# A change to a kernel

A Trainium2 kernel in Tile for eight cores. Each change is traced through the code before it is run; then its result is given, and at the end why.

## The inputs

From the reference program:

~~~python
kernel_name = 'mk_conv_seq_d2_conv_nchw64_1021e3'
~~~

The reference program's inputs, by name, type and shape, before any split over the cores:

~~~text
x: bfloat16 [16, 64, 64, 64]
L0_conv_conv_w1: bfloat16 [64, 64, 3, 3]
L0_conv_conv_b1: bfloat16 [64]
L0_conv_conv_w2: bfloat16 [64, 64, 3, 3]
L0_conv_conv_b2: bfloat16 [64]
L0_conv_in_proj_w: bfloat16 [64, 256]
L0_conv_conv1d_w: bfloat16 [128, 1, 4]
L0_conv_conv1d_b: bfloat16 [128]
L0_conv_x_proj_w: bfloat16 [128, 36]
L0_conv_dt_proj_w: bfloat16 [4, 128]
L0_conv_dt_proj_b: bfloat16 [128]
L0_conv_A_log: bfloat16 [128, 16]
L0_conv_D: bfloat16 [128]
L0_conv_out_proj_w: bfloat16 [128, 64]
L1_conv_w_cam: bfloat16 [64, 64]
L1_conv_w_q: bfloat16 [32, 64]
L1_conv_w_k: bfloat16 [32, 64]
L1_conv_w_v: bfloat16 [64, 64]
L1_conv_w_bn: bfloat16 [64, 128]
~~~

## The kernel

This version passes the check below.

~~~python
import concourse.bass as bass
import concourse.tile as tile
from concourse import mybir
from concourse.masks import make_identity
F32 = mybir.dt.float32
I32 = mybir.dt.int32
BF = mybir.dt.bfloat16
AF = mybir.ActivationFunctionType
ALU = mybir.AluOpType
AX = mybir.AxisListType
T = 1024
CHUNKS = (((0, 1024), (1024, 1024), (2048, 1024), (3072, 1024)),
          ((0, 1024), (1024, 1024), (2048, 1024), (3072, 512), (3584, 512)))
NS = 16
PIECES = ((0, 4), (4, 7), (7, 8))
def input_shard_spec():
    return {"x": (("core_a", "core_b", "hbm"), None, None, None)}
def kernel(tc, ins, outs):
    nc = tc.nc
    out = outs[0]
    with tc.sbuf_pool(name="sb", bufs=1) as sb, tc.psum_pool(name="ps", bufs=1) as ps:
        K(tc, nc, ins, out, sb, ps).run()
class Im:
    pass
class InOrder:
    def __init__(self, tc, eng):
        self.tc, self.eng = tc, eng
    def __getattr__(self, name):
        f = getattr(self.eng, name)
        def g(*a, **k):
            return self.tc.keep_in_program_order(f(*a, **k))
        return g
class Engines:
    def __init__(self, tc, nc):
        self.dram_tensor = nc.dram_tensor
        for e in ("tensor", "vector", "scalar", "gpsimd", "sync"):
            setattr(self, e, InOrder(tc, getattr(nc, e)))
class K:
    def __init__(self, tc, nc, ins, out, sb, ps):
        self.tc, self.nc, self.ins, self.out, self.sb, self.ps = tc, Engines(tc, nc), ins, out, sb, ps
        self.raw = nc
        self.pw = {k[8:]: v for k, v in ins.items() if k.startswith("L0_conv_")}
        self.aw = {k[8:]: v for k, v in ins.items() if k.startswith("L1_conv_")}
        self.n = 0
    def t(self, shape, dt, tag, bufs=1):
        self.n += 1
        return (self.scan if tag in ("da", "dl", "db", "h", "br", "cr") else self.sb).tile(shape, dt, name=f"{tag}_{self.n}", tag=tag, bufs=bufs)
    def big(self):
        self.n += 1
        return self.ps.tile([128, 1024], F32, name=f"big_{self.n}", tag="big", bufs=2)
    def yb(self):
        self.n += 1
        return self.ps.tile([128, 1024], F32, name=f"y_{self.n}", tag="y", bufs=1)
    def mm(self, shape=(128, 512), dt=F32):
        self.n += 1
        tag = "av" if self.swap else "m"
        return self.ps.tile(list(shape), dt, name=f"m_{self.n}", tag=tag, bufs=1)
    def av(self):
        self.n += 1
        if self.late and self.mp is not None:
            self.job_evac()
        self.swap = self.late and not self.swap
        for f in self.pend.pop(self.swap, []):
            f()
        tag = "m" if self.swap else "av"
        return self.ps.tile([128, 512], F32, name=f"av_{self.n}", tag=tag, bufs=1)
    def job(self, pe, evac, eng="v", first=True):
        self.mq[0 if first else 1].append((pe, evac, eng))
    def job_evac(self, eng="va"):
        if self.mp is not None and self.mp[2] in eng:
            ev, x, _ = self.mp
            self.mp = None
            ev(x)
            return True
        return False
    def job_start(self):
        if self.mp is None:
            for q in self.mq:
                if q:
                    pe, ev, e = q.pop(0)
                    self.mp = (ev, pe(), e)
                    return
    def later(self, d, f):
        assert d > 0
        self.misc.setdefault(self.hs + d, []).append(f)
    def run_misc(self):
        for f in self.misc.pop(self.hs, []):
            f()
        self.job_evac()
    def run(self):
        self.misc, self.hs = {}, 0
        scan_pool = self.tc.sbuf_pool(name="scan", bufs=1)
        self.scan = scan_pool.__enter__()
        self.hold, self.inflight, self.block = False, 0, False
        self.tail, self.sends, self.swap, self.late = False, [], False, False
        self.pend = {}
        self.mq, self.mp = ([], []), None
        self.groups, self.units, self.cur_av, self.acc_ev = [], [], None, None
        self.t_dve = self.t_act = 0.0
        z = self.t([128, 512], BF, "P", 3)
        nc0 = self.nc
        nc0.vector.memset(z[:], 0.0)
        pz = self.yb()
        def warm(n):
            for _ in range(n):
                nc0.tensor.matmul(pz[:, 0:512], z[:, 0:128], z[:], start=True, stop=True)
        warm(7)
        self.weights()
        self.conv_alloc()
        self.conv_weights(1, lambda: warm(2))
        self.conv1(0, 16, True)
        self.conv1(16, 17, True)
        self.conv_weights(2, lambda: None)
        self.scan_weights()
        warm(4)
        self.conv2(0, 16, True)
        warm(5)
        im = self.im = [self.setup_image(0), self.setup_image(1)]
        self.pre([(im[0], 0)], [], True)
        steps = [(i, c, k) for i in range(2) for c in range(len(CHUNKS[i])) for k in range(NS // 2)]
        N = len(steps)
        def at(st, f):
            self.misc.setdefault(2 * st, []).append(f)
        at(-3, lambda: self.conv1(17, 33))
        at(-2, self.attn_weights)
        at(0, lambda: self.conv2(16, 32))
        at(2, lambda: self.pre([(im[0], 1)], [(im[0], 0), (im[0], 1)]))
        at(3, lambda: self.conv1(33, 49))
        at(5, lambda: self.conv2(32, 48))
        at(7, lambda: self.pre([(im[0], 2), (im[1], 2)], [(im[0], 2), (im[1], 2)]))
        at(9, lambda: self.conv1(49, 64))
        at(12, lambda: self.conv2(48, 64))
        at(15, lambda: self.pre([(im[0], 3), (im[1], 3)], [(im[0], 3), (im[1], 3)]))
        at(23, lambda: self.pre([(im[1], 0), (im[1], 1)], [(im[1], 0), (im[1], 1)]))
        self.S = {}
        for s in range(-3, N + 2):
            if s + 3 < N:
                i, c, k = steps[s + 3]
                self.loads(s + 3, im[i], c, k)
            if 0 <= s + 2 < N:
                self.da(s + 2)
            for m in range(2):
                self.hs = 2 * s + m
                if 0 <= s < N:
                    self.scan1(s, m)
                if m == 0:
                    self.dbu_ahead(s, N)
                self.run_misc()
                if 0 <= s < N:
                    f = self.S[s].n / T
                    self.fill((3.0 if s < 46 else 3.8) * f, 1.04 * f)
                self.job_start()
                while self.sends:
                    self.sends.pop(0)()
            if 0 <= s < N:
                self.hc(s)
            if 2 <= s <= N + 1:
                self.sums(s - 2)
                i, c, k = steps[s - 2]
                if k == NS // 2 - 1:
                    self.later(2, lambda i=i, c=c: self.post(im[i], c))
        scan_pool.__exit__(None, None, None)
        recv_pool = self.tc.sbuf_pool(name="recv", bufs=1)
        self.recv = recv_pool.__enter__()
        self.tail, self.late, self.nb = True, True, 0
        while self.misc or self.work() or self.mp or any(self.mq):
            self.hs += 1
            self.run_misc()
            if self.work():
                self.unit()
            self.job_start()
            while self.sends:
                self.sends.pop(0)()
        recv_pool.__exit__(None, None, None)
    def fill(self, dve, act):
        self.t_dve += dve
        self.t_act += act
        while self.work() and not self.block and self.t_act + 0.9 <= self.t_dve:
            self.unit()
            self.t_act += 0.9
            if not self.job_evac("a"):
                self.job_start()
        if not self.work():
            self.t_act = max(self.t_act, self.t_dve)
    def weights(self):
        nc, t, pw, aw = self.nc, self.t, self.pw, self.aw
        self.xin = t([128, 64, 64], BF, "vT", 2)
        xf = self.ins["x"].rearrange("b c h w -> (b c) h w")
        self.wb, self.cw, self.cb, self.cbs = [], [], [], []
        for k in (1, 2):
            wb = t([128, 128, 9], BF, "h", 4)
            nc.vector.memset(wb[0:64, 64:128, :], 0.0)
            nc.vector.memset(wb[64:128, 0:64, :], 0.0)
            b0 = t([128, 1], BF, f"cb{k}b")
            self.wb.append((wb, b0))
        def conv_dma(k):
            wb, b0 = self.wb[k - 1]
            for im in range(2):
                (nc.scalar, nc.sync)[im].dma_start(
                    out=wb[64 * im:64 * im + 64, 64 * im:64 * im + 64, :].rearrange("p a b -> p (a b)"),
                    in_=pw[f"conv_w{k}"].rearrange("o i a b -> o (i a b)"))
            for im in range(2):
                nc.scalar.dma_start(out=b0[64 * im:64 * im + 64, :], in_=pw[f"conv_b{k}"][:].unsqueeze(1))
        conv_dma(1)
        nc.sync.dma_start(out=self.xin[:, 0:18, :], in_=xf[:, 0:18, :])
        conv_dma(2)
        D = self.D = {}
        def load(name, shape):
            if name not in D:
                D[name] = t(shape, BF, *{"c1": ("fw", 2), "wj": ("res", 2)}.get(name, (name,)))
            return nc.sync.dma_start
        for im in range(2):
            load("win", [128, 256])(out=D["win"][64 * im:64 * im + 64, :], in_=pw["in_proj_w"][:, :])
        load("xp", [128, 36])(out=D["xp"][:], in_=pw["x_proj_w"][:, :])
        load("dtw", [4, 128])(out=D["dtw"][:], in_=pw["dt_proj_w"][:, :])
        load("c1", [128, 128, 4])(out=D["c1"][:].rearrange("p d j -> p (d j)"),
             in_=pw["conv1d_w"].rearrange("d a j -> (d a j)").unsqueeze(0).broadcast_to([128, 512]))
        for name in ("conv1d_b", "dt_proj_b", "D"):
            load(name, [128, 1])(out=D[name][:], in_=pw[name][:].unsqueeze(1))
        alv = pw["A_log"].rearrange("(g d) n -> n d g", d=8)
        for n in range(NS):
            load("al", [128, NS])(out=D["al"][8 * n:8 * n + 8, :], in_=alv[n])
        for r0, r1 in ((18, 34), (34, 64)):
            nc.sync.dma_start(out=self.xin[:, r0:r1, :], in_=xf[:, r0:r1, :])
        load("wq", [32, 64])(out=D["wq"][:], in_=aw["w_q"][:, :])
        load("wk", [32, 64])(out=D["wk"][:], in_=aw["w_k"][:, :])
        load("wcam", [64, 64])(out=D["wcam"][:], in_=aw["w_cam"][:, :])
        load("wbn", [64, 128])(out=D["wbn"][:], in_=aw["w_bn"][:, :])
        load("wv", [128, 64])(out=D["wv"][64:128, :], in_=aw["w_v"][:, :])
        for im in range(2):
            load("wo", [128, 2, 64])(out=D["wo"][:, im, :], in_=pw["out_proj_w"][:, :])
        self.wo = D["wo"]
        idf = t([128, 128], F32, "idf")
        make_identity(self.raw, idf[:])
        idb = t([128, 128], BF, "idb")
        nc.vector.tensor_copy(idb[:], idf[:])
        self.idf, self.idb = idf, idb
    def conv_weights(self, k, between):
        nc, t = self.nc, self.t
        wb, b0 = self.wb[k - 1]
        wt = t([128, 9, 128], BF, f"cwt{k}")
        for n0, n1, tag in ((0, 5, "m"), (5, 9, "av")):
            p = self.ps.tile([128, 5, 128], BF, name=f"cwp{k}{n0}", tag=tag, bufs=1)
            for j in range(n0, n1):
                self.nc.tensor.transpose(p[:, j - n0, :], wb[:, :, j], self.idb[:])
            nc.vector.tensor_copy(wt[:, n0:n1, :], p[:, 0:n1 - n0, :])
        self.cw.append(wt)
        between()
        b1 = t([128, 1], F32, f"cb{k}f")
        nc.vector.tensor_copy(b1[:], b0[:])
        b2 = t([128, 1], F32, f"cb{k}s")
        nc.vector.tensor_scalar(b2[:], b1[:], 0.01, None, ALU.mult)
        self.cbs.append(b2)
        self.cb.append(b1)
    def scan_weights(self):
        nc, t, D = self.nc, self.t, self.D
        idf, idb = self.idf, self.idb
        self.win, self.xp = D["win"], D["xp"]
        p = self.mm((4, 128), BF)
        nc.tensor.transpose(p[:], self.xp[:, 0:4], idb[:])
        xpT = t([4, 128], BF, "xpT")
        nc.vector.tensor_copy(xpT[:], p[:])
        p = self.mm((128, 128))
        nc.tensor.matmul(p[:], xpT[:], D["dtw"][:], start=True, stop=True)
        self.wdt = t([128, 128], BF, "wdt")
        nc.vector.tensor_copy(self.wdt[:], p[:])
        wj = t([128, 4, 128], BF, "res", 2)
        for j in range(4):
            nc.vector.tensor_tensor(wj[:, j, :], self.win[:, 0:128], D["c1"][:, :, j], ALU.mult)
        self.wj = wj
        def vec(key):
            b1 = t([128, 1], F32, key + "f")
            nc.vector.tensor_copy(b1[:], D[key][:])
            return b1
        self.c1b = vec("conv1d_b")
        self.dtb = vec("dt_proj_b")
        Dv = vec("D")
        self.diagD = t([128, 128], BF, "diagD")
        nc.vector.tensor_scalar(self.diagD[:], idf[:], Dv[:], None, ALU.mult)
        i8 = t([128, 8], F32, "i8")
        nc.vector.tensor_reduce(i8[:], idf[:].rearrange("p (n d) -> p d n", d=8), axis=AX.X, op=ALU.add)
        self.sel = t([128, 4, 32], BF, "sel")
        nc.vector.memset(self.sel[:], 0.0)
        for r in range(4):
            nc.vector.tensor_copy(self.sel[:, r, 8 * r:8 * r + 8], i8[:])
        alf = t([128, NS], F32, "alf")
        nc.vector.tensor_scalar(alf[:], D["al"][:], 85.0, None, ALU.min)
        ae = t([128, NS], F32, "ae")
        nc.scalar.activation(ae[:], alf[:], AF.Exp)
        self.A = t([128, NS], F32, "A")
        nc.vector.tensor_scalar(self.A[:], ae[:], -1.0, None, ALU.mult)
    def attn_weights(self):
        nc, t, D = self.nc, self.t, self.D
        idf, idb = self.idf, self.idb
        self.gT = t([64, 2, 64], BF, "gT")
        self.gb = t([64, 128], F32, "gb")
        self.wvc = t([64, 128], BF, "wvc")
        self.wbnT = t([128, 64], BF, "wbnT")
        ga = t([64, 64], F32, "gabs")
        g1 = t([64, 1], F32, "g1")
        def mm(shape, dt, f):
            def pe():
                p = self.mm(shape, dt)
                f(p)
                return p
            return pe
        def evac_g(p):
            nc.vector.tensor_copy(self.gT[:, 0, :], p[:])
            nc.vector.tensor_copy(self.gT[:, 1, :], p[:])
            nc.scalar.activation(ga[:], p[:], AF.Abs, accum_out=g1[:])
        def evac_b(p):
            g2 = t([64, 1], F32, "g2")
            nc.vector.tensor_reduce(g2[:], p[:], axis=AX.X, op=ALU.add)
            g3 = t([64, 1], F32, "g3")
            nc.vector.tensor_scalar(g3[:], g1[:], g2[:], 0.5, ALU.add, ALU.mult)
            nc.vector.tensor_copy(self.gb[:], g3[:].to_broadcast([64, 128]))
        self.job(mm((64, 64), F32, lambda p: nc.tensor.matmul(p[:], D["wq"][:], D["wk"][:], start=True, stop=True)), evac_g)
        self.job(mm((64, 64), BF, lambda p: nc.tensor.transpose(p[:], D["wcam"][:], idb[0:64, 0:64])),
                 lambda p: nc.vector.tensor_copy(self.wvc[:, 64:128], p[:]))
        self.job(mm((64, 64), F32, lambda p: nc.tensor.transpose(p[:], ga[:], idf[0:64, 0:64])), evac_b)
        self.job(mm((128, 64), BF, lambda p: nc.tensor.transpose(p[:], D["wbn"][:], idb[0:64, 0:64])),
                 lambda p: nc.vector.tensor_copy(self.wbnT[:], p[:]))
        self.job(mm((64, 64), F32, lambda p: nc.tensor.matmul(p[:], D["wv"][64:128, :], self.wbnT[64:128, :], start=True,
                                                              stop=True)),
                 lambda p: nc.vector.tensor_copy(self.wvc[:, 0:64], p[:]))
    def conv_alloc(self):
        self.y1 = self.t([128, 64, 64], BF, "vT", 2)
        self.y2 = self.t([128, 64, 64], BF, "xk", 2)
    def conv1(self, r0, r1, first=False):
        self.conv(self.xin, self.y1, 0, r0, r1, first)
    def conv2(self, r0, r1, first=False):
        self.conv(self.y1, self.y2, 1, r0, r1, first)
    def conv(self, src, dst, k, row0, row1, first):
        nc, t = self.nc, self.t
        taps = [(1, 1)] + [(a, b) for a in range(3) for b in range(3) if (a, b) != (1, 1)]
        self.flush()
        self.block = True
        p = self.big()
        for r0 in range(row0, row1, 8):
            r1 = min(r0 + 8, row1)
            off = 64 * (r0 - row0)
            po = p[:, off:off + 64 * (r1 - r0)].rearrange("p (r w) -> p r w", w=64)
            for q, (dy, dx) in enumerate(taps):
                lo = max(r0, 1 - dy)
                hi = min(r1, 65 - dy)
                wl, wh = max(0, 1 - dx), min(64, 65 - dx)
                self.nc.tensor.matmul(
                    po[:, lo - r0:hi - r0, wl:wh], self.cw[k][:, dy * 3 + dx, :],
                    src[:, lo + dy - 1:hi + dy - 1, wl + dx - 1:wh + dx - 1],
                    start=(q == 0), stop=(q == 8))
        if first:
            self.conv_evac(dst, k, row0, row1, p, first)
        else:
            self.later(1, lambda: self.conv_evac(dst, k, row0, row1, p, first))
    def conv_evac(self, dst, k, row0, row1, p, first):
        nc = self.nc
        self.block = False
        x = p[:, 0:64 * (row1 - row0)]
        y = dst[:, row0:row1, :].rearrange("p r w -> p (r w)")
        if first:
            lo = self.t([128, T], F32, "qp", 2)
            n = 64 * (row1 - row0)
            nc.scalar.activation(lo[:, 0:n], x, AF.Identity, bias=self.cbs[k][:], scale=0.01)
            nc.vector.scalar_tensor_tensor(y, x, self.cb[k][:], lo[:, 0:n], ALU.add, ALU.max)
        else:
            nc.scalar.activation(y, x, AF.Identity, bias=self.cb[k][:])
            def leak():
                z = self.t([128, T], BF, "P", 3)[:, 0:64 * (row1 - row0)]
                nc.vector.tensor_scalar(z, y, 0.01, None, ALU.mult)
                nc.vector.tensor_tensor(y, y, z, ALU.max)
            self.later(2, leak)
            self.t_act += 1.0
    def setup_image(self, i):
        t = self.t
        im = Im()
        im.i = i
        im.u, im.zs, im.dr, im.acc = {}, {}, {}, {}
        im.xk = None
        im.carry = t([128, NS], BF, "carry", 2)
        im.xm = im.res = im.mc = None
        im.done, im.stored, im.piece = [], [], {}
        im.mine = self.nc.dram_tensor(f"mine_{i}", [64, 4096], BF)
        return im
    def pre(self, us_of, zs_of, first=False):
        nc, t = self.nc, self.t
        H = (slice(0, 512), slice(512, 1024))
        us = {}
        self.flush()
        def store(im, name, c, src, rows, eng=nc.scalar):
            d = nc.dram_tensor(f"{name}_{im.i}_{c}", [rows, T], BF)
            im.dr.setdefault(c, {})[name] = d
            if first:
                eng.dma_start(out=d[:, :], in_=src)
            else:
                self.later(2, lambda: nc.sync.dma_start(out=d[:, :], in_=src))
        def project(group, w, taps):
            ps = [self.big() for _ in group]
            for q in range(2):
                for n, j in enumerate(taps):
                    for (im, c), p in zip(group, ps):
                        pt = slice(64 * im.i, 64 * im.i + 64)
                        y = self.y2[pt].rearrange("p r w -> p (r w)")
                        s0 = c * T + 512 * q
                        sh = 3 - j
                        lo = max(s0, sh)
                        nc.tensor.matmul(p[:, 512 * q + lo - s0:512 * q + 512], w(pt, j), y[:, lo - sh:s0 + 512 - sh],
                                         start=(n == 0), stop=(n == len(taps) - 1))
            return ps
        pu = project(us_of, lambda pt, j: self.wj[pt, j, :], (3, 2, 1, 0))
        def rest():
            for (im, c), p in zip(us_of, pu):
                us[im.i, c] = t([128, T], BF, "u", 2)
                nc.scalar.activation(us[im.i, c][:], p[:], AF.Silu, bias=self.c1b[:])
            for (im, c), p in zip(zs_of, project(zs_of, lambda pt, j: self.win[pt, 128:256], (3,))):
                z = t([128, T], BF, "zs", 2)
                nc.scalar.activation(z[:], p[:], AF.Silu)
                store(im, "zs", c, z[:], 128)
            for im, c in us_of:
                u = us[im.i, c]
                de = t([128, T], BF, "de", 2)
                p = self.big()
                for q in range(2):
                    nc.tensor.matmul(p[:, H[q]], self.wdt[:], u[:, H[q]], start=True, stop=True)
                nc.scalar.activation(de[:], p[:], AF.Softplus, bias=self.dtb[:])
                store(im, "de", c, de[:], 128)
                du = t([128, T], BF, "du", 2)
                eng = nc.vector if first else nc.gpsimd
                eng.tensor_tensor(du[:], de[:], u[:], ALU.mult)
                store(im, "du", c, du[:], 128, nc.sync)
            bcs = t([64, T], BF, "bcs", 2)
            p = self.big()
            for q in range(2):
                for n, (im, c) in enumerate(us_of):
                    nc.tensor.matmul(p[32 * n:32 * n + 32, H[q]], self.xp[:, 4:36], us[im.i, c][:, H[q]], start=True,
                                     stop=True, tile_position=(0, 32 * n))
            m = 32 * len(us_of)
            nc.scalar.activation(bcs[0:m, :], p[0:m, :], AF.Copy)
            for n, (im, c) in enumerate(us_of):
                store(im, "bc", c, bcs[32 * n:32 * n + 32, :], 32)
                store(im, "u", c, us[im.i, c][:], 128)
            self.t_act += 2 * len(us_of) + len(zs_of) + 0.9 + 3.9
            self.block = False
        if first:
            rest()
        else:
            self.block = True
            self.later(1, rest)
    def loads(self, s, im, c, k):
        nc, t = self.nc, self.t
        o = Im()
        self.S[s] = o
        t0, n = CHUNKS[im.i][c]
        o.im, o.c, o.k, o.n = im, c, k, n
        dr = im.dr[t0 // T]
        ts = slice(t0 % T, t0 % T + n)
        de, du, bc = dr["de"], dr["du"], dr["bc"]
        if k == 2:
            im.u[c] = t([128, T], BF, "ul", 2)
            nc.sync.dma_start(out=im.u[c][:, 0:n], in_=dr["u"][:, ts])
        if k == 7:
            im.zs[c] = t([128, T], BF, "zl", 2)
            nc.sync.dma_start(out=im.zs[c][:, 0:n], in_=dr["zs"][:, ts])
        dev = de[:, ts].rearrange("(j r d) t -> r d j t", r=4, d=8)
        duv = du[:, ts].rearrange("(j r d) t -> r d j t", r=4, d=8)
        r, jj = k // 2, k % 2
        o.dl = t([128, 2, T], BF, "dl", 3)
        o.db = t([128, 2, T], BF, "db", 4)
        for tile_, view in ((o.dl, dev), (o.db, duv)):
            for m in range(2):
                nc.sync.dma_start(out=tile_[:, m, 0:n],
                                  in_=view[r][:, 2 * jj + m, :].unsqueeze(0).broadcast_to([16, 8, n]))
            if k == 0 and tile_ is o.dl:
                im.br = t([128, T], BF, "br", 2)
                nc.sync.dma_start(out=im.br[:, 0:n], in_=bc[0:16, ts].unsqueeze(1).broadcast_to([16, 8, n]))
        if k == 0:
            im.cr = t([128, T], BF, "cr", 2)
            nc.sync.dma_start(out=im.cr[:, 0:n], in_=bc[16:32, ts].unsqueeze(1).broadcast_to([16, 8, n]))
        o.br, o.cr = im.br, im.cr
    def dbu_ahead(self, s, N):
        for d in (1, 2):
            if 0 <= s + d < N and (d == 2) == ((s + d) % 4 == 3):
                self.dbu(s + d)
    def dbu(self, s):
        o = self.S[s]
        n = o.n
        eng = self.nc.gpsimd if s % 4 == 3 else self.nc.vector
        eng.tensor_tensor(o.db[:, :, 0:n], o.db[:, :, 0:n], o.br[:, 0:n].unsqueeze(1).to_broadcast([128, 2, n]),
                          ALU.mult)
    def da(self, s):
        o = self.S[s]
        o.da = []
        for m in range(2):
            g = 4 * (2 * (o.k % 2) + m) + o.k // 2
            d = self.t([128, T], F32, "da", 6)
            self.nc.scalar.activation(d[:, 0:o.n], o.dl[:, m, 0:o.n], AF.Exp, scale=self.A[:, g:g + 1])
            o.da.append(d)
    def scan1(self, s, m):
        nc = self.nc
        o = self.S[s]
        if m == 0:
            o.h = self.t([128, 2, T], BF, "h", 4)
        g = 2 * o.k + m
        init = 0.0 if o.c == 0 else o.im.carry[:, g:g + 1]
        nc.vector.tensor_tensor_scan(o.h[:, m, 0:o.n], o.da[m][:, 0:o.n], o.db[:, m, 0:o.n], init, ALU.mult, ALU.add)
    def hc(self, s):
        nc = self.nc
        o = self.S[s]
        n = o.n
        if o.c < len(CHUNKS[o.im.i]) - 1:
            nc.gpsimd.tensor_copy(o.im.carry[:, 2 * o.k:2 * o.k + 2].unsqueeze(2), o.h[:, :, n - 1:n])
        nc.gpsimd.tensor_tensor(o.h[:, :, 0:n], o.h[:, :, 0:n], o.cr[:, 0:n].unsqueeze(1).to_broadcast([128, 2, n]),
                                ALU.mult)
    def sums(self, s):
        nc = self.nc
        o = self.S.pop(s)
        im, c = o.im, o.c
        r, jj = o.k // 2, o.k % 2
        if o.k == 0:
            im.py = self.yb()
            for q in range(o.n // 512):
                nc.tensor.matmul(im.py[:, 512 * q:512 * q + 512], self.diagD[:], im.u[c][:, 512 * q:512 * q + 512],
                                 start=True, stop=False)
        for q in range(o.n // 512):
            for m in range(2):
                j = 2 * jj + m
                nc.tensor.matmul(im.py[32 * j:32 * j + 32, 512 * q:512 * q + 512], self.sel[:, r, :],
                                 o.h[:, m, 512 * q:512 * q + 512], start=False, stop=(r == 3),
                                 tile_position=(0, 32 * j))
    def post(self, im, c):
        nc, t = self.nc, self.t
        t0, n = CHUNKS[im.i][c]
        nq = n // 512
        sl = slice(t0, t0 + n)
        H = (slice(0, 512), slice(512, 1024))
        eng = "a" if im.i == 0 else "v"
        yg = t([128, T], BF, "yg", 1)
        nc.vector.tensor_tensor(yg[:, 0:n], im.py[:, 0:n], im.zs[c][:, 0:n], ALU.mult)
        x1 = t([128, T], BF, "x1", 1)
        if im.xk is None:
            im.xk = t([128, 4096], BF, "xk", 2)
            im.qp = t([128, 4096], BF, "qp", 2)
            im.vT = t([128, 32, 192], BF, "vT", 2)
            nc.gpsimd.memset(im.vT[:, :, 64:128], 1.0)
        def out_proj(q):
            def pe():
                p = self.mm()
                self.nc.tensor.matmul(p[:], self.wo[:].rearrange("p a b -> p (a b)"), yg[:, H[q]], start=True, stop=True)
                return p
            def evac(p):
                self.evac(im, x1[:, H[q]], p[:])
                if q == nq - 1:
                    self.later(2 if im.i == 0 else 1, bound)
            self.job(pe, evac, eng)
        def bound():
            xm = t([64, 1], F32, "xm", 4)
            nc.vector.tensor_reduce(xm[:], x1[0:64, 0:n], axis=AX.X, op=ALU.max, apply_absolute_value=True)
            if im.xm is not None:
                xn = t([64, 1], F32, "xm", 4)
                nc.vector.tensor_tensor(xn[:], xm[:], im.xm[:], ALU.max)
                xm = xn
            im.xm = xm
            if c == 0:
                im.x1d = nc.dram_tensor(f"x1_{im.i}", [64, 4096], BF)
            nc.sync.dma_start(out=im.x1d[:, sl], in_=x1[0:64, 0:n])
            x2 = t([64, 1], F32, "x2", 2)
            nc.vector.tensor_tensor(x2[:], xm[:], xm[:], ALU.mult)
            def pe():
                p = self.mm((128, 1))
                self.nc.tensor.matmul(p[:], self.gb[:], x2[:], start=True, stop=True)
                return p
            def evac(p):
                s = t([128, 1], F32, "s", 2)
                nc.vector.tensor_scalar(s[:], p[:], 30.0, None, ALU.is_le)
                im.s = s
                nc.vector.tensor_scalar(im.xk[:, sl], x1[:, 0:n], s[:], None, ALU.mult)
                for q in range(nq):
                    qproj(q)
                for h in range(nq):
                    values(h)
                if t0 + n == 4096:
                    self.fallback(im)
            self.later(1, lambda: self.job(pe, evac))
        def qproj(q):
            def pe():
                p = self.mm()
                self.nc.tensor.matmul(p[:], self.gT[:].rearrange("p a b -> p (a b)"), x1[0:64, H[q]], start=True, stop=True)
                return p
            def evac(p):
                dst = im.qp[:, t0 + 512 * q:t0 + 512 * q + 512]
                if im.i == 0:
                    self.nc.scalar.activation(dst, p[:], AF.Copy, scale=im.s[:])
                    self.t_act += 0.5
                else:
                    nc.vector.tensor_scalar(dst, p[:], im.s[:], None, ALU.mult)
            self.job(pe, evac, eng)
        def values(h):
            m0 = t0 // 128 + 4 * h
            def pe():
                p = self.mm()
                for q in range(4):
                    m = m0 + q
                    self.nc.tensor.matmul(p[:, 128 * q:128 * q + 128], im.xk[0:64, 128 * m:128 * m + 128], self.wvc[:],
                             start=True, stop=True)
                return p
            def evac(p):
                dst = im.vT[:, m0:m0 + 4, :].rearrange("p a (b e) -> p a b e", b=3)[:, :, 0:3:2, :]
                self.evac(im, dst, p[:].rearrange("p (a b e) -> p a b e", a=4, b=2))
                if h == nq - 1:
                    self.extend(im, c)
            self.job(pe, evac, eng)
        for q in range(nq):
            out_proj(q)
    def evac(self, im, dst, src):
        if im.i == 0:
            self.nc.scalar.activation(dst, src, AF.Copy)
            self.t_act += 0.5
        else:
            self.nc.vector.tensor_copy(dst, src)
    def extend(self, im, c):
        t0, n = CHUNKS[im.i][c]
        k1 = (t0 + n) // 128
        pending = {g[1]: g for g in self.groups if g[0] is im}
        for qb in range(k1 // 4):
            if qb in pending:
                pending[qb][3] = k1
            else:
                self.groups.append([im, qb, 0 if qb >= t0 // 512 else t0 // 128, k1])
        if k1 == 32:
            self.groups.sort(key=lambda g: (g[0].i, g[1]) if g[0] is im else (g[0].i, 0))
    def work(self):
        return self.units or self.groups
    def peek(self, j):
        while len(self.units) <= j and self.groups:
            im, qb, m0, m1 = self.groups.pop(0)
            self.units += [[im, qb, m, m == m0, m == m1 - 2, None, (m - m0) // 2] for m in range(m0, m1, 2)]
        return self.units[j] if j < len(self.units) else None
    def energy(self, u):
        if u is None or u[5] is not None:
            return
        im, qb, m = u[0:3]
        if self.tail:
            self.nb += 1
        u[5] = p = self.yb() if self.tail and self.nb % 3 == 0 else self.big()
        self.inflight += 1
        for g in range(2):
            self.nc.tensor.matmul(p[:, 512 * g:512 * g + 512],
                                  im.xk[64 * g:64 * g + 64, 128 * (m + g):128 * (m + g) + 128],
                                  im.qp[64 * g:64 * g + 64, 512 * qb:512 * qb + 512], start=True, stop=True)
    def unit(self):
        nc, t = self.nc, self.t
        u = self.peek(0)
        im, qb, m, first, end, _, _ = u
        self.energy(u)
        if not self.hold:
            self.energy(self.peek(1))
        pt = t([128, 1024], BF, "P", 3)
        nc.scalar.activation(pt[:], u[5][:], AF.Exp)
        self.inflight -= 1
        if not self.hold:
            if not self.tail:
                if not end:
                    self.energy(self.peek(2))
            elif u[6] % 2 == 0:
                self.energy(self.peek(2))
                self.energy(self.peek(3))
        if self.acc_ev is not None:
            self.acc_ev()
            self.acc_ev = None
        if first:
            self.cur_av = self.av()
        po = self.cur_av
        for g in range(2):
            nc.tensor.matmul(po[:], im.vT[:, m + g, 0:128], pt[:, 512 * g:512 * g + 512],
                             start=(first and g == 0), stop=(end and g == 1))
        if end and not self.hold and not self.tail:
            self.energy(self.peek(2))
        self.units.pop(0)
        if end:
            def ev():
                a = t([128, 512], F32, "acc", 9)
                old = im.acc.get(qb)
                r = a[:].bitcast(BF)[:, 0:512] if m == 30 else a[:]
                def close():
                    im.acc[qb] = a
                    if m == 30:
                        im.done.append(qb)
                        if im.mc is not None:
                            self.finals(im)
                if late:
                    if old is None:
                        nc.vector.tensor_copy(r, po[:])
                    else:
                        nc.vector.tensor_tensor(r, po[:], old[:], ALU.add)
                    close()
                else:
                    nc.scalar.activation(r if old is None else a[:], po[:], AF.Copy)
                    self.t_act += 0.48
                    def add():
                        if old is not None:
                            nc.gpsimd.tensor_tensor(r, a[:], old[:], ALU.add)
                        close()
                    self.later(1, add)
            late = self.late
            if self.tail or not self.work():
                ev()
            elif late:
                pend = self.pend.setdefault(self.swap, [])
                pend.append(ev)
                def run():
                    while pend:
                        pend.pop()()
                self.later(1, run)
            else:
                self.acc_ev = ev
    def channel(self, im):
        nc, t = self.nc, self.t
        e0 = t([64, 64], F32, "ce0", 2)
        e = t([64, 64], F32, "ce", 2)
        sm = t([64, 1], F32, "csm", 2)
        nm = t([64, 1], F32, "cnm", 2)
        def energy():
            p = self.mm((64, 64))
            for m in range(32):
                self.nc.tensor.matmul(p[:], im.vT[:, m, 128:192], im.vT[:, m, 128:192], start=(m == 0), stop=(m == 31))
            return p
        def rowmax(p):
            mx = t([64, 1], F32, "cmx", 2)
            nc.vector.tensor_copy(e0[:], p[:])
            nc.vector.tensor_reduce(mx[:], e0[:], axis=AX.X, op=ALU.max)
            nc.vector.tensor_scalar(nm[:], mx[:], -1.0, None, ALU.mult)
            self.later(2, lambda: self.nc.scalar.activation(e[:], e0[:], AF.Exp, bias=nm[:], accum_out=sm[:]))
            self.later(3, normalise)
        def normalise():
            r = t([64, 1], F32, "crc", 2)
            nc.vector.reciprocal(r[:], sm[:])
            at = t([64, 64], BF, "cat", 2)
            nc.vector.tensor_scalar(at[:], e[:], r[:], None, ALU.mult)
            def pe():
                p = self.mm((64, 64))
                self.nc.tensor.matmul(p[:], at[:], self.wbnT[0:64, :], start=True, stop=True)
                return p
            def evac(p):
                im.mc = t([64, 64], BF, "mc", 2)
                nc.vector.tensor_copy(im.mc[:], p[:])
                self.finals(im)
            self.later(1, lambda: self.job(pe, evac))
        self.job(energy, rowmax)
    def finals(self, im):
        done, im.done = im.done, []
        for n, qb in enumerate(done):
            self.later(n + 1, lambda qb=qb: self.final(im, qb))
    def final(self, im, qb):
        nc, t = self.nc, self.t
        a = im.acc[qb][:].bitcast(BF)
        w = [None]
        def pe0():
            p = self.mm((128, 4, 128), BF)
            for j in range(4):
                nc.tensor.transpose(p[:, j, :], a[:, 128 * j:128 * j + 128], self.idb[:])
            return p
        def evac0(p):
            r = t([128, 4], F32, "fr", 2)
            nc.vector.reciprocal(r[:], p[:, :, 64])
            w[0] = t([128, 4, 64], BF, "fw", 2)
            nc.vector.tensor_tensor(w[0][:], p[:, :, 0:64], r[:].unsqueeze(2).to_broadcast([128, 4, 64]), ALU.mult)
            self.later(1, lambda: self.job(pe1, evac1))
        def pe1():
            pf = self.mm((64, 512))
            qs = slice(512 * qb, 512 * qb + 512)
            nc.tensor.matmul(pf[:], im.mc[:], im.xk[0:64, qs], start=True, stop=False)
            for j in range(4):
                nc.tensor.matmul(pf[:, 128 * j:128 * j + 128], w[0][:, j, :], self.idb[:], start=False, stop=(j == 3))
            return pf
        def evac1(pf):
            qs = slice(512 * qb, 512 * qb + 512)
            if im.i == 0:
                res = t([64, 512], BF, "res", 2)[:]
                nc.vector.scalar_tensor_tensor(res, pf[:], im.s[0:64, :], im.xk[0:64, qs], ALU.mult, ALU.add)
                nc.sync.dma_start(out=im.mine[:, qs], in_=res)
                return
            b0, b1 = [p for p in PIECES if p[0] <= qb < p[1]][0]
            h = 256 * (b1 - b0)
            mine = im.piece.setdefault(b0, self.recv_tile([128, h], f"mine_{b0}") if b0 not in im.piece else None)
            lo = 512 * (qb - b0)
            hi = lo + 512
            for half in range(2):
                x0, x1 = max(lo, h * half), min(hi, h * half + h)
                if x0 < x1:
                    nc.vector.scalar_tensor_tensor(
                        mine[64 * half:64 * half + 64, x0 - h * half:x1 - h * half], pf[:, x0 - lo:x1 - lo], im.s[0:64, :],
                        im.xk[0:64, 512 * b0 + x0:512 * b0 + x1], ALU.mult, ALU.add)
            im.stored.append(qb)
            if all(q in im.stored for q in range(b0, b1)):
                self.sends.append(lambda: self.send(im, b0, b1, mine))
        self.job(pe0, evac0, first=False)
    def recv_tile(self, shape, name):
        return self.recv.tile(shape, BF, name=name, tag=name, bufs=1)
    def send(self, im, b0, b1, mine):
        nc = self.raw
        from concourse.kernels.custom_comms.mesh import tile_mesh_allgather_device
        o = self.out.rearrange("(r i) c h w -> r i c (h w)", i=2)[:, im.i, :, 512 * b0:512 * b1]
        h = 256 * (b1 - b0)
        ev = self.recv_tile([128, 8, h], f"every_{im.i}_{b0}")
        tile_mesh_allgather_device(self.tc, ev[:], mine[:], "R p f -> S p R f", replica_groups=[list(range(8))])
        for n in range(2):
            (nc.sync, nc.gpsimd)[n].dma_start(out=o[:, :, h * n:h * n + h].rearrange("r c f -> c r f"),
                                              in_=ev[64 * n:64 * n + 64, :, :])
    def send_first(self):
        im = self.im[0]
        mine = self.recv_tile([128, 2048], "mine_first")
        for n in range(2):
            self.raw.sync.dma_start(out=mine[64 * n:64 * n + 64, :], in_=im.mine[:, 2048 * n:2048 * n + 2048])
        self.send(im, 0, 8, mine)
    def flush(self):
        self.hold = True
        while self.inflight:
            self.unit()
            self.t_act += 0.9
        self.hold = False
    def fallback(self, im):
        tc, nc, t = self.tc, self.raw, self.t
        if im.i == 0:
            self.later(1, lambda: self.channel(im))
            return
        s = t([1, 3], F32, "sall")
        si = t([1, 3], I32, "si")
        for i in range(2):
            self.nc.vector.tensor_copy(s[:, i:i + 1], self.im[i].s[0:1, :])
        self.nc.vector.tensor_tensor(s[:, 2:3], s[:, 0:1], s[:, 1:2], ALU.mult)
        self.nc.vector.tensor_copy(si[:], s[:])
        v = []
        def load():
            v.extend(nc.values_load(si[:, i:i + 1], min_val=0, max_val=1) for i in (2, 0, 1))
        def branch():
            if self.mp is not None:
                self.job_evac()
            if self.tail:
                for j in range(3):
                    self.energy(self.peek(j))
            with tc.If(v[0] < 1):
                for i in range(2):
                    with tc.If(v[1 + i] < 1):
                        self.true_max(self.im[i])
                        if i == 0:
                            nc.sync.dma_start(out=self.im[0].mine[:, :], in_=self.im[0].xk[0:64, :])
            self.sends.append(self.send_first)
            self.later(1, lambda: self.channel(im))
        self.later(2, load)
        self.later(4, branch)
    def true_max(self, im):
        tc, nc, t = self.tc, self.raw, self.t
        X = im.xk[0:64, :]
        nc.sync.dma_start(out=X, in_=im.x1d[:, :])
        vS = [t([128, 16, 64], BF, "de", 2) for _ in range(2)]
        cS = [t([128, 16, 64], BF, "bcs", 2) for _ in range(2)]
        for m in range(32):
            if m % 4 == 0:
                p = self.mm()
            nc.tensor.matmul(p[:, 128 * (m % 4):128 * (m % 4) + 128], X[:, 128 * m:128 * m + 128],
                             self.wvc[:], start=True, stop=True)
            if m % 4 == 3:
                pv = p[:].rearrange("p (a e) -> p a e", a=4)
                ms = slice(m % 16 - 3, m % 16 + 1)
                nc.vector.tensor_copy(vS[m // 16][:, ms, :], pv[:, :, 0:64])
                nc.vector.tensor_copy(cS[m // 16][:, ms, :], pv[:, :, 64:128])
        p = self.mm((64, 64))
        for m in range(32):
            nc.tensor.matmul(p[:], cS[m // 16][:, m % 16, :], cS[m // 16][:, m % 16, :], start=(m == 0), stop=(m == 31))
        mx = t([64, 1], F32, "cmx", 2)
        nc.vector.tensor_reduce(mx[:], p[:], axis=AX.X, op=ALU.max)
        nm = t([64, 1], F32, "cnm", 2)
        nc.vector.tensor_scalar(nm[:], mx[:], -1.0, None, ALU.mult)
        e = t([64, 64], F32, "ce", 2)
        sm = t([64, 1], F32, "csm", 2)
        nc.scalar.activation(e[:], p[:], AF.Exp, bias=nm[:], accum_out=sm[:])
        r = t([64, 1], F32, "crc", 2)
        nc.vector.reciprocal(r[:], sm[:])
        at = t([64, 64], BF, "cat", 2)
        nc.vector.tensor_scalar(at[:], e[:], r[:], None, ALU.mult)
        p = self.mm((64, 64))
        nc.tensor.matmul(p[:], at[:], self.wbnT[0:64, :], start=True, stop=True)
        mc = t([64, 64], BF, "smc")
        nc.vector.tensor_copy(mc[:], p[:])
        qs = t([64, 128], BF, "sq")
        mx8 = t([128, 8], F32, "smx")
        nmx = t([128, 1], F32, "snm")
        sums = t([128, 8], F32, "ssum")
        rs = t([128, 1], F32, "srs")
        acc = t([128, 64], F32, "sacc")
        w = t([128, 64], BF, "sw")
        P = t([128, 512], BF, "P", 3)
        PT = t([128, 4, 128], BF, "P", 3)
        with tc.For_i(0, 4096, 128) as i:
            xq = im.xk[0:64, bass.ds(i, 128)]
            p = self.mm((64, 128))
            nc.tensor.matmul(p[:], self.gT[:, 0, :], xq, start=True, stop=True)
            nc.vector.tensor_copy(qs[:], p[:])
            def energy(b):
                p = self.mm()
                nc.tensor.matmul(p[:], qs[:], X[:, 512 * b:512 * b + 512], start=True, stop=True)
                return p
            for b in range(8):
                p = energy(b)
                nc.vector.tensor_reduce(mx8[:, b:b + 1], p[:], axis=AX.X, op=ALU.max)
            nc.vector.tensor_reduce(nmx[:], mx8[:], axis=AX.X, op=ALU.max)
            nc.vector.tensor_scalar(nmx[:], nmx[:], -1.0, None, ALU.mult)
            for b in range(8):
                p = energy(b)
                nc.scalar.activation(P[:], p[:], AF.Exp, bias=nmx[:], accum_out=sums[:, b:b + 1])
                p = self.mm((128, 4, 128), BF)
                for j in range(4):
                    nc.tensor.transpose(p[:, j, :], P[:, 128 * j:128 * j + 128], self.idb[:])
                nc.vector.tensor_copy(PT[:], p[:])
                p = self.mm((128, 64))
                for j in range(4):
                    nc.tensor.matmul(p[:], PT[:, j, :], vS[b // 4][:, 4 * (b % 4) + j, :], start=(j == 0), stop=(j == 3))
                if b == 0:
                    nc.vector.tensor_copy(acc[:], p[:])
                else:
                    nc.vector.tensor_tensor(acc[:], p[:], acc[:], ALU.add)
            nc.vector.tensor_reduce(rs[:], sums[:], axis=AX.X, op=ALU.add)
            nc.vector.reciprocal(rs[:], rs[:])
            nc.vector.tensor_scalar(w[:], acc[:], rs[:], None, ALU.mult)
            p = self.mm((64, 128))
            nc.tensor.matmul(p[:], w[:], self.idb[:], start=True, stop=False)
            nc.tensor.matmul(p[:], mc[:], xq, start=False, stop=False)
            nc.tensor.matmul(p[:], self.idb[0:64, 0:64], xq, start=False, stop=True)
            nc.vector.tensor_copy(im.xk[64:128, bass.ds(i, 128)], p[:])
        nc.sync.dma_start(out=X, in_=im.xk[64:128, :])
~~~

## The check

Each version is built for the chip and then run in the instruction-level simulator with its race detector on. The run must end, and the outputs must be finite and agree with the reference within bounds. A version can fail by a data race, a semaphore race, a deadlock, NaN or inf, wrong values, a read of memory that it has not written, or a refusal by the build. The simulator fills memory that was never written with NaN and refuses most reads of bytes that still belong to an earlier tile. Tile gives a tile its slot at its first write; tiles of one tag take their slots in the order in which the code first writes them, while other ready work may be reordered; a deadlock over slots is found when the kernel is built.

## Change 1, to the kernel above

~~~diff
--- before.py
+++ after.py
@@ -379,6 +379,7 @@
         im.carry = t([128, NS], BF, "carry", 2)
         im.xm = im.res = im.mc = None
         im.done, im.stored, im.piece = [], [], {}
+        im.final = i == 0
         im.mine = self.nc.dram_tensor(f"mine_{i}", [64, 4096], BF)
         return im
     def pre(self, us_of, zs_of, first=False):
@@ -746,6 +747,8 @@
             self.later(1, lambda: self.job(pe, evac))
         self.job(energy, rowmax)
     def finals(self, im):
+        if not im.final:
+            return
         done, im.done = im.done, []
         for n, qb in enumerate(done):
             self.later(n + 1, lambda qb=qb: self.final(im, qb))
@@ -819,8 +822,8 @@
         self.hold = False
     def fallback(self, im):
         tc, nc, t = self.tc, self.raw, self.t
+        self.later(1, lambda: self.channel(im))
         if im.i == 0:
-            self.later(1, lambda: self.channel(im))
             return
         s = t([1, 3], F32, "sall")
         si = t([1, 3], I32, "si")
@@ -844,7 +847,9 @@
                         if i == 0:
                             nc.sync.dma_start(out=self.im[0].mine[:, :], in_=self.im[0].xk[0:64, :])
             self.sends.append(self.send_first)
-            self.later(1, lambda: self.channel(im))
+            im.final = True
+            if im.mc is not None:
+                self.finals(im)
         self.later(2, load)
         self.later(4, branch)
     def true_max(self, im):
@@ -888,8 +893,8 @@
         rs = t([128, 1], F32, "srs")
         acc = t([128, 64], F32, "sacc")
         w = t([128, 64], BF, "sw")
-        P = t([128, 512], BF, "P", 3)
-        PT = t([128, 4, 128], BF, "P", 3)
+        P = t([128, 512], BF, "u", 2)
+        PT = t([128, 4, 128], BF, "zs", 2)
         with tc.For_i(0, 4096, 128) as i:
             xq = im.xk[0:64, bass.ds(i, 128)]
             p = self.mm((64, 128))
~~~

### Trace

1. The hunks in order.
   - `setup_image` adds `im.final = i == 0`: a Python flag, True for image 0 and False for image 1.
   - `finals` returns early when the flag is False, before `done, im.done = im.done, []`.
   - `fallback` schedules `channel` one slot later for both images. This touches tags `ce0`, `ce`, `csm`, `cnm`, `cmx`, `crc`, `cat`, `mc` and a PSUM tile from `mm`.
   - `branch` no longer schedules `channel`; it sets `im.final = True` and calls `finals` if `im.mc` exists.
   - `true_max` moves `P` from tag `P` to `u` (2 slots) and `PT` from tag `P` to `zs` (2 slots).

2. Names. `final` is also a method, but of class K: `self.final(im, qb)`. The flag sits on an `Im` object, so nothing is shadowed. `im.mc` is set to None in `setup_image`, so the test in `branch` has a value. `im` in `branch` is image 1, since image 0 returns earlier.

3. Schedule by hand. Image 1's last chunk is (3584, 512), so nq = 1. Its `post` is queued at the last loop trip with `later(2, ...)`, so it runs in the tail, where `late` and `tail` are True. Let h be the slot in which the evac of `bound` runs.
   - h: `qproj(0)` and `values(0)` enter mq[0]; `fallback` queues channel at h+1, load at h+2, branch at h+4. `job_start` starts qproj.
   - h+1: `channel` appends `energy` to mq[0]; qproj is evacuated; values starts.
   - h+2: load; values is evacuated and `extend` runs; energy starts.
   - h+3: `rowmax` writes e0 and nm, queues the Exp for h+5 and `normalise` for h+6.
   - h+4: branch. h+5: Exp. h+6: normalise. h+7: the mc job is queued and started; h+8: mc is written.

4. Does `energy` read `im.vT[:, m, 128:192]` before all 32 blocks are written? mq[0] is a FIFO, and `values` precedes `energy` in it. `job_start` starts nothing while `mp` is set, so the values evac is issued first. Blocks 28 to 31 come from that evac, the rest from earlier chunks. Tile tracks the read after write.

5. Can a final of image 1 slip in before the branch? `close` appends to `im.done` and calls `finals` only once mc exists. By step 3 mc arrives at h+8, after the flag turned True at h+4. Were mc earlier, the early return would leave `im.done` intact, and the new call in `branch` would drain it. Each qb is scheduled once either way, because `finals` swaps the list out. So `evac1` of image 1 still reads `im.xk` after `true_max` may have rewritten it.

6. Values when the branch is taken. With s = 0, xk and the projected values are zero, so `energy` is zero and mc is finite whether computed before or after the Ifs, because `true_max` does not write vT. The final is `pf*s + xk`, which gives the rewritten xk. With s = 1 nothing changes. The values agree with the old order.

7. PSUM at the branch. Does the energy tile of `channel` still hold the single slot of `m` or `av` when `true_max` calls `self.mm()`? `rowmax` copies p into e0 and reduces e0, so p's last read is at h+3. `branch` begins with `if self.mp is not None:` and `self.job_evac()`, which empties any later job, such as a final of a leftover image. In the tail, `unit` runs `ev()` at once, and `mm` takes the tag that `cur_av` does not have. No PSUM tile of these jobs stays open across the Ifs in mm's tag.

8. SBUF slots now held across the Ifs: image 1's e0 (`ce0`, used only by channel) and nm (`cnm`, 2 slots). `ce` and `csm` get image 1's slots at h+5, after the Ifs, although `t()` ran at h+1, because a slot comes with the first write.
   For `cnm` the first writes run: image 0's nm, image 1's nm, the nm of `true_max(0)`, the nm of `true_max(1)`. Image 0's is long released. `true_max(0)` takes that slot, image 1's nm keeps the other until the Exp at h+5. `true_max(1)` needs the slot of `true_max(0)`, which is released after its own Exp, inside the first inner If.
   Is a release inside one If usable by the next? `smc`, `sq` and `smx` have one slot each and are first written in both `true_max` bodies, so that is already required by the passing build. Slots come from a free pool, not a fixed rotation, so image 1's live nm does not have to leave first. A rotation would be a cycle, since its Exp stands behind the Ifs; the free pool closes it.

9. `cmx`: image 1's mx is last read by nm at h+3, before the branch. `crc`, `cat` and `mc` of image 1 are first written from h+6 on, after the Ifs. No cross hold.

10. `P` under `u`, `PT` under `zs`. Slots are 1024 bf16 = 2048 bytes; the new tiles are 512 bf16 = 1024 bytes, so space does not grow. Previous owners are the tiles of `pre`; the last one was launched at `at(23, ...)`, with stores two slots after `rest`. Those DMAs are ordered before the reuse by the tile releases, and no `pre` follows. Two slots, two `true_max` bodies: P takes one each, PT likewise. P is written by the Exp before the transposes read all 512 columns; PT is written whole by `tensor_copy(PT[:], p[:])` before the matmuls. Dtypes stay BF, so the transposes into a BF PSUM tile stay legal.

11. `send_first` needs all eight finals of image 0 in `mine`. Does the earlier channel push one past h+4? Its energy takes one mq[0] turn at h+2, ahead of mq[1]. Image 0's last extension follows chunk 3, whose `post` runs near step 34 of 72; it adds at most 6·4 + 2·16 = 56 units if earlier groups were drained, sorted ahead of image 1's. `fill` grants roughly two units per half-step, so they end around step 50, and the finals after them drain one job per half-step. About twenty steps remain, so one lost turn does not reach them.

12. Neighbours of the moved instructions. PE runs energy's 32 matmuls before the branch's `peek` energies; vector's `rowmax` comes between values' evac and the branch. The channel calls pass through `InOrder`, in code order, and every consumer follows its producer in it. The `values_load` on `si` is unaffected, and `If` values are the same.

13. Weighing. The riskiest new access is image 1's nm, written at h+3 and read by the Exp behind the Ifs while `true_max` allocates from the same two-slot `cnm`; it is closed by release inside the first If and free-pool allocation. The gating of finals keeps the order against the rewritten xk. What remains is a slot deadlock at build if allocation behaves otherwise. The forecast is a pass.

Verdict before the run: it passes the check (chance of passing: 83 in 100).

### Result

The version deadlocked.

~~~text
concourse.bass_interp.DeadlockException: Deadlock detected!
Tile cnm_1185_4414 (needed by I-4316, BassTileConditionalBlock from kernel.py::843) is waiting for a slot of tag 'cnm' of pool 'sb' (bufs=2); only 1 of that tag's slots is held (by cnm_1161_4208), but this control-flow block can't start until as many are free as its body uses.
If the tiles on a line above must be live at the same time, raise bufs= for their tag or give some of them another tag.
Core 0, ins I-4899, InstMatmult from kernel.py::31 deadlocked waiting for instruction I-4895, InstDMACopy from kernel.py::934 to complete in instruction I-4899
Core 0, ins I-4900, InstMatmult from kernel.py::31 deadlocked waiting for instruction I-4894, InstTensorCopy from kernel.py::933 to complete in instruction I-4900
Core 0, ins I-4900, InstMatmult from kernel.py::31 deadlocked waiting for instruction I-4899, InstMatmult from kernel.py::31 to start in instruction I-4900
Core 0, ins I-4901, InstMatmult from kernel.py::31 deadlocked waiting for instruction I-4900, InstMatmult from kernel.py::31 to start in instruction I-4901
Core 0, ins I-4904, InstDMACopy from kernel.py::815 deadlocked waiting for instruction I-4606, InstDMACopy from kernel.py::848 to complete in instruction I-4904
Core 0, ins I-4905, InstDMACopy from kernel.py::815 deadlocked waiting for instruction I-4606, InstDMACopy from kernel.py::848 to complete in instruction I-4905
Core 0, ins I-4912, InstRemoteDMABroadcastHostgenTriggerAnt from custom_comms/mesh.py::144 deadlocked waiting for instruction I-4904, InstDMACopy from kernel.py::815 to complete in instruction I-4912
Core 0, ins I-4912, InstRemoteDMABroadcastHostgenTriggerAnt from custom_comms/mesh.py::144 deadlocked waiting for instruction I-4905, InstDMACopy from kernel.py::815 to complete in instruction I-4912
Core 0, ins I-4913, InstRemoteWaitInc from custom_comms/mesh.py::156 deadlocked wa
~~~

## Trying a fix

The message says that the block at line 843, the outer `with tc.If(v[0] < 1):`, cannot start: `cnm` has 2 slots, `cnm_1161` holds one, and the body, with an `nm` in each of two `true_max` calls, needs both free. Moving `channel` into `fallback` puts image 1's `rowmax` in slot h+3, before `branch` at h+4. It writes `nm` there, but the Exp that reads it is queued for h+5, behind the block in program order. So block and Exp wait on each other. The later lines, the last one cut, follow from this. A repair must hold no tag of the body across the block. Deferring `nm` alone would leave `mx` holding `cmx`, so both move to the Exp's slot; only `e0`, in its own tag `ce0`, crosses.

~~~diff
--- before.py
+++ after.py
@@ -726,9 +726,11 @@
             return p
         def rowmax(p):
-            mx = t([64, 1], F32, "cmx", 2)
             nc.vector.tensor_copy(e0[:], p[:])
-            nc.vector.tensor_reduce(mx[:], e0[:], axis=AX.X, op=ALU.max)
-            nc.vector.tensor_scalar(nm[:], mx[:], -1.0, None, ALU.mult)
-            self.later(2, lambda: self.nc.scalar.activation(e[:], e0[:], AF.Exp, bias=nm[:], accum_out=sm[:]))
+            def exponent():
+                mx = t([64, 1], F32, "cmx", 2)
+                nc.vector.tensor_reduce(mx[:], e0[:], axis=AX.X, op=ALU.max)
+                nc.vector.tensor_scalar(nm[:], mx[:], -1.0, None, ALU.mult)
+                nc.scalar.activation(e[:], e0[:], AF.Exp, bias=nm[:], accum_out=sm[:])
+            self.later(2, exponent)
             self.later(3, normalise)
         def normalise():
~~~

Image 1's `mx` and `nm` are first written at h+5, after the block, so both slots of `cmx` and `cnm` are free when it starts. `e0` crosses in `ce0`, which `true_max` never uses. No tile or byte is added, and `normalise` still follows one slot after the Exp. The remaining risk is a second held tag that this deadlock hid, such as `u` or `zs`, but their `pre` tiles end well before. A pass is expected. Chance of passing: 87 in 100.

The patched version passed the check.

The run confirms that the block can start once `mx` and `nm` wait for the `Exp`'s slot; the patched version was not run on a chip. The patch cures the fault. It gives up part of the early work: the maximum and its negation run two slots later for both images, behind the block for image 1, while `energy` and the copy into `e0` stay ahead. No run tested deferring `nm` alone; by the rule in the message, `mx` would then have held one of the two slots of `cmx` across the block. The reasoning before the patch is too strict where it says that a repair must hold no tag of the body across the block: a tag may be held there as long as as many of its slots stay free as the body uses for tiles first written in it.

## Why change 1 failed

The deciding rule comes from the message: an outer Tile `If` starts only when each tag whose tiles in its body are all first written there, such as `cnm` here, has free as many slots as its whole body uses, whatever an inner `If` would release on the way. In the passing kernel `branch` itself queued `channel` after the Ifs, so image 1's `nm` was first written behind the block and held nothing that the block needed.

On a chip. The build stops while the instructions are being ordered, so no program exists and nothing reaches a chip.

The trace in hindsight. Step 8 went wrong. It found the right tile, held across the Ifs in the right tag, then closed it with "the free pool closes it". It assumed that the slot of `true_max(0)` could pass to `true_max(1)` while image 1's `nm` kept the other, and never asked whether the outer If takes its slots before it begins.

Its support from `smc`, `sq` and `smx` proves only reuse of one slot inside the block, since nothing outside holds those tags. That an If is scheduled as one unit should have raised the question of reservation. Step 13 repeated the closure, though it did name a slot deadlock at build as the remaining risk.

The h to h+8 timeline of step 3 holds on recount, and step 10's retagging stayed in the patched version. Step 6 claims too much when it says that with s = 0 `xk` and the projected values are zero: `s` comes from a running maximum, and each chunk's slice is scaled by the `s` of that chunk, so slices written before the bound failed may be nonzero. Its conclusion needs only finite values, and the deadlock does not turn on it.

To carry over. When work is moved ahead of a Tile `If`, list each tile written before the block and last read behind it, and compare its tag's free slots with all the slots that the whole block body uses for tiles first written in it, not with what one inner arm needs at a time.
